# A change to a kernel

A Trainium2 kernel in raw Bass. Each change is traced through the code before it is run; then its result is given, and at the end why.

## The inputs

From the reference program:

~~~python
kernel_name = 'mk_prb_d2_jaxref_r8_95a273'
~~~

The reference program's inputs, by name, type and shape:

~~~text
L0_attn_x: float32 [2, 1024, 256]
L0_attn_W_rvk: float32 [768, 256]
L0_attn_W_out: float32 [256, 256]
L0_attn_time_decay: float32 [256]
L0_attn_time_first: float32 [256]
L0_ffn_Wr: float32 [256, 4]
L0_ffn_br: float32 [4]
L0_ffn_Wg: float32 [4, 256, 1024]
L0_ffn_Wu: float32 [4, 256, 1024]
L0_ffn_Wd: float32 [4, 1024, 256]
L1_attn_block_values: float32 [128, 64, 64, 16]
L1_attn_cols: int32 [128]
L1_attn_rows: int32 [128]
L1_ffn_weight: float32 [256, 256]
L1_ffn_rram_variation: float32 [256, 256]
~~~

## The kernel

This version passes the check below. Parts that the changes do not touch are left out, as marked.

~~~python
from contextlib import ExitStack
import numpy as np
import concourse.bass as bass
from concourse import mybir
F32 = mybir.dt.float32
I32 = mybir.dt.int32
F32R = mybir.dt.float32r
ALU = mybir.AluOpType
ACT = mybir.ActivationFunctionType
AX = mybir.AxisListType
ds = bass.ds
P = 128
BATCH, SEQ, C = 2, 1024, 256
NT = BATCH * SEQ // P
KC = C // P
NE, FF = 4, 1024
KF = FF // P
MT = NT + NE - 1
LOADS = MT + 2
CX = C + 2
LEAD, STAGED = 96, 12
QT = 512
ROUNDS = BATCH * SEQ // QT
NBLK, BS, KS = 128, 64, 16
NROW = SEQ // BS
TAPS = KS // 2
XW = C + KS
HW = XW // 2
HC = C // 2
SUPERS = 4
MACROS = 2 * SUPERS
BW = KS * BS // 2
MW = 2 * BW
TRASH = MACROS * TAPS * 2
RING = 4
TH_X, TH_W, SC_W = 0.33, 0.2, 0.6
EPS = 1e-5
UNIT = 12
EXPS = 6
STATE = 5
RP = 6
def col_of(i):
    b, half, m = i // 8, (i % 8) // 4, i % 4
    return (2 * half + b) * QT + m * P
def build(nc, x, w_rvk, w_out, decay, first, w_r, b_r, w_g, w_u, w_d, blocks, cols, rows, w_t, rram, out):
    x_v = x.rearrange("(i p) c -> p i c", p=P)
    out_v = out.rearrange("(i p) c -> p i c", p=P)
    slots_x = nc.dram_tensor("slots_x", (LOADS * P, CX), F32).ap()
    slots_y = nc.dram_tensor("slots_y", (MT * P, C), F32).ap()
    rows_y = nc.dram_tensor("rows_y", ((NT + 2) * P, C), F32).ap()
    with ExitStack() as ctx:
        place = {}
        def sb(name, shape, dt=F32):
            place[name] = -(-nc.sbuf_base // 32) * 32
            return ctx.enter_context(nc.sbuf_tensor(name, shape, dt))
        def over(name, base, first_col, cols_):
            return nc.alloc_sbuf_tensor_at(name, [P, cols_], F32R, offset=place[base] + 4 * first_col)[:, :]
        def bank(name):
            return ctx.enter_context(nc.psum_tensor(name, [P, 512], F32))
        def sem(name):
            return ctx.enter_context(nc.semaphore(name))
        per_e = 3 * KC * FF
        per_r = 3 * KC * QT
        assert 2 * per_r == per_e and ROUNDS == 4
        big = sb("big", [P, NE * per_e + per_r + STATE * (QT + 1) + 2 * QT])
        up_at, down_at = KC * FF, 2 * KC * FF
# ... lines 67 to 70 left out
        def part(cols_):
            nonlocal at
            at += cols_
            assert at <= NE * per_e
            return big[:, at - cols_:at]
        xc = part(NT * XW).rearrange("p (b i u) -> p b i u", b=BATCH, i=NROW // 2)
        staged = kvr0[:, :, :, :, :].rearrange("p a c q t -> p (a c q t)").rearrange("p (n c) -> p n c", n=STAGED)
        yg_at = at
        yg = part(NT * C).rearrange("p (i c) -> p i c", i=NT)
# ... lines 80 to 83 left out
        xn = big[:, per_e:per_e + NT * CX].rearrange("p (i c) -> p i c", i=NT)
        acc_runs = acc[:, :].rearrange("p (g o) -> p g o", o=BS)
        acc_slots = acc[:, 0:acc_cols].rearrange("p (g w) -> p g w", g=MACROS)
        ring = sb("ring", [P, RING, BW])
        w2 = [w.rearrange("p (h j m) -> p h j m", h=2, j=TAPS)
              for w in (kvr0[:, :, :, :, :].rearrange("p a c q t -> p (a c q t)")[:, 0:2 * MW],
                        ring[:, :, :].rearrange("p n w -> p (n w)"), acc[:, 0:2 * MW], acc[:, 2 * MW:4 * MW])]
        xd = part(BATCH * (NROW // 2) * 3 * HW).rearrange("p (b i q k) -> p b i q k", b=BATCH, i=NROW // 2, q=3)
        w_sum = part((SUPERS - 1) * MW).rearrange("p (s j m) -> p s j m", s=SUPERS - 1, j=TAPS)
        spare = part(MW).rearrange("p (h j o) -> p h j o", h=2, j=TAPS)
        halved = part(2 * MW).rearrange("p (h j q o) -> p h j q o", h=2, j=TAPS, q=2)
        wk = big[:, NE * per_e:]
        opq = wk[:, per_r:per_r + STATE * (QT + 1)].rearrange("p (a t) -> p a t", a=STATE)
# ... lines 97 to 111 left out
        w_at = per_e + NT * CX
        assert w_at + KC * 3 * C <= 2 * per_e
        wrvk_sb = big[:, w_at:w_at + KC * 3 * C].rearrange("p (k c) -> p k c", k=KC)
        wr_sb = sb("wr_sb", [P, KC, NE])
# ... lines 116 to 123 left out
        before = th[:, 0, 0:P]
        after = h[:, 0:P]
# ... lines 126 to 133 left out
        tiles = sb("tiles", [P, LOADS])
        rows_i = sb("rows_i", [P, NBLK], I32)
        cols_i = sb("cols_i", [P, NBLK], I32)
        rc_i = sb("rc_i", [P, 2], I32)
        slot_i = sb("slot_i", [P, NBLK], I32)
        spill = sb("spill", [P, NBLK])
        lower = sb("lower", [P, 1])
        rp_i = sb("rp_i", [P, 2], I32)
        cp_i = sb("cp_i", [P, NBLK], I32)
        own_half = sb("own_half", [P, NBLK])
        srow_i = sb("srow_i", [P, MACROS], I32)
        scol_i = sb("scol_i", [P, MACROS], I32)
# ... lines 146 to 167 left out
        wr_2 = over("wr_2", "big", e2 + NT * P * KC + KC * 3 * C, KC * 2 * NE).rearrange("p (k e) -> p k e", k=KC)
        assert NT * P * KC + KC * 3 * C + KC * 2 * NE <= per_e
        lg = b1[:, 0:64].rearrange("p (i e) -> p i e", e=NE)
        mx = b1[:, 64:80]
# ... lines 172 to 198 left out
        py = bank("py")
# ... lines 200 to 222 left out
        s_tv = sem("s_tv")
        s_wh = sem("s_wh")
        s_wl = sem("s_wl")
        s_lg = sem("s_lg")
        s_sub = sem("s_sub")
        s_el = sem("s_el")
        s_oh = sem("s_oh")
        s_cn = sem("s_cn")
        s_pi = sem("s_pi")
        s_pos = sem("s_pos")
        s_fb = sem("s_fb")
        s_gp = sem("s_gp")
        s_gd = sem("s_gd")
        s_gt = sem("s_gt")
        s_cv = sem("s_cv")
        s_sc = sem("s_sc")
        s_bk = [sem(f"s_bk{n}") for n in range(RING)]
        s_ba = sem("s_ba")
        s_xs = sem("s_xs")
        s_xt = sem("s_xt")
        s_xe = sem("s_xe")
        s_gu = sem("s_gu")
        s_th = sem("s_th")
        s_ha = sem("s_ha")
        s_h = sem("s_h")
        s_tr = sem("s_tr")
        s_ht = sem("s_ht")
        s_y = sem("s_y")
        s_ye = sem("s_ye")
        s_id = sem("s_id")
        s_yt = [sem("s_yt0"), sem("s_yt1")]
        s_st = [sem(f"s_st{n}") for n in range(4)]
        s_ys = [sem("s_ys0"), sem("s_ys1")]
        s_rv = sem("s_rv")
        s_re = sem("s_re")
        s_wk = sem("s_wk")
        s_ex = sem("s_ex")
        s_cu = sem("s_cu")
        s_hs = sem("s_hs")
        s_cab = sem("s_cab")
        s_l1 = sem("s_l1")
        s_gy = [sem(f"s_gy{n}") for n in range(4)]
        s_zz = sem("s_zz")
        s_at = sem("s_at")
        s_e = sem("s_e")
        s_a1 = sem("s_a1")
        s_v1 = sem("s_v1")
        s_q0 = sem("s_q0")
        s_q2 = sem("s_q2")
        s_q1 = sem("s_q1")
        s_nm = sem("s_nm")
        s_ln = sem("s_ln")
        s_lo = sem("s_lo")
        s_xq = sem("s_xq")
        s_w1 = sem("s_w1")
        s_qt = sem("s_qt")
        s_qe = sem("s_qe")
        s_f = sem("s_f")
        s_fa = sem("s_fa")
        s_z1 = sem("s_z1")
        s_za = sem("s_za")
        s_sd2 = sem("s_sd2")
# ... lines 285 to 293 left out
        N_CONST = 21
        WARM_UP = 12
        E3_TURN = 22
        MID = 8
        CHUNKS = 12
        X_TURN = 29
        EXPS_AT = 19
        SOFTMAX_AT = 6
        N_SMALL = 7
        def stepper(s):
            count = [0]
            def step(eng, ins):
                ins.then_inc(s, 1)
                count[0] += 1
                eng.wait_ge(s, count[0])
            return step
        E3_TILE = 9
        ROUND_TILES = 4
        LOOP = 2
        TAIL = LOOP + ROUND_TILES * (ROUNDS - 1)
        MAYBE = MT - 2
        def rest(eng, tile_, finish):
            used = eng.value_load(used_i[0:1, 0:1], min_val=NT, max_val=MT)
            def from_(s):
                if s == MT:
                    return finish(s - 1)
                with eng.If(used > s):
                    tile_(s)
                    from_(s + 1)
                with eng.If(used < s + 1):
                    finish(s - 1)
            from_(MAYBE)
        def skip_counts(eng, pairs_):
            for s_, now, _ in pairs_:
                eng.wait_ge(s_, now)
            for s_, _, more in pairs_:
                eng.sem_inc(s_, more)
        @block.sync
        def _(sp):
            def load_x(n):
                sp.dma_start(x_in[:, 4 * n:4 * n + 4, :], x_v[:, 4 * n:4 * n + 4, :]).then_inc(s_x[n], 16)
# ... lines 335 to 341 left out
            sp.dma_start(dec[:, :], decay).then_inc(s_c, 16)
            sp.dma_start(uv[:, :], first).then_inc(s_c, 16)
            sp.dma_start(rows_i[:, :], rows.partition_broadcast(P)).then_inc(s_c, 16)
            sp.dma_start(cols_i[:, :], cols.partition_broadcast(P)).then_inc(s_c, 16)
# ... lines 346 to 352 left out
            def load_part(e, part_):
                w = big[:, e * per_e:(e + 1) * per_e]
                to = (w[:, 0:up_at], w[:, up_at:down_at], w[:, down_at:])[part_]
                from_ = (w_g, w_u, w_d)[part_][e]
                sp.dma_start(to.rearrange("p (k f) -> p k f", k=KF if part_ == 2 else KC),
                             from_.rearrange("(k p) f -> p k f", p=P)).then_inc(s_we[e], 16)
            def load_chunk(e, part_, q):
                w = big[:, e * per_e:(e + 1) * per_e]
                if part_ == 2:
                    to = w[:, down_at + q * 2 * C:down_at + (q + 1) * 2 * C].rearrange("p (k c) -> p k c", k=2)
                    from_ = w_d[e, q * 2 * P:(q + 1) * 2 * P, :].rearrange("(k p) c -> p k c", p=P)
                else:
                    k, at_ = q // 2, q % 2 * (FF // 2)
                    to = w[:, (up_at if part_ else 0) + k * FF + at_:][:, 0:FF // 2]
                    from_ = (w_u if part_ else w_g)[e, k * P:(k + 1) * P, at_:at_ + FF // 2]
                sp.dma_start(to, from_).then_inc(s_we[e], 16)
            def expert_here(e):
                sp.wait_ge(s_we[e], 16 * (CHUNKS if e else 3))
                sp.sem_inc(s_wt, 1)
            for n in range(RING):
                sp.dma_start(ring[:, n, :], blocks[n]).then_inc(s_bk[n], 16)
            sp.wait_ge(s_xo, NT)
            for q in range(3):
                load_part(0, q)
            sp.wait_ge(s_sc, 16 * NT)
            sp.dma_start(xs[:, :], slots_x[0:P, :]).then_inc(s_xs, 16)
            sp.dma_start(ids[:, 0:2], slots_x[0:P, C:CX].bitcast(I32)).then_inc(s_id, 16)
            full = NBLK // RING
            def refill(n, slot):
                sp.wait_ge(s_ba, n - RING + 1)
                one = blocks[n:n + 1] if isinstance(n, int) else blocks[ds(n, 1)]
                sp.dma_start(ring[:, slot, :], one.rearrange("a p w -> p (a w)")).then_inc(s_bk[slot], 16)
            def refills_with(e, first_turn):
                for m in range(CHUNKS):
                    refill(RING * first_turn + m, m % RING)
                    load_chunk(e, m // 4, m % 4)
            def refills(a_, b_):
                with sp.Fori(a_, b_) as i:
                    for n in range(RING):
                        refill(RING * i + n, n)
            expert_here(0)
            refills(1, 2)
            sp.wait_ge(s_rv, RP * ROUNDS)
            refills_with(1, 2)
            refills(5, 6)
            expert_here(1)
            refills_with(2, 6)
            refills(9, 10)
            expert_here(2)
            refills(10, E3_TURN)
            sp.wait_ge(s_wk, UNIT * KC * (ROUNDS - 1))
            refills_with(NE - 1, E3_TURN)
            expert_here(NE - 1)
            def stage(k):
                sp.wait_ge(s_ys[k % 2], 16 * (k // 2 + 2))
                if k >= STAGED:
                    sp.wait_ge(s_yt[k % 2], 16 * ((k - STAGED) // 2 + 1))
                sp.dma_start(staged[:, k % STAGED, :], slots_y[k * P:(k + 1) * P, :]).then_inc(s_st[k % 4], 16)
            late = [(x1[:, 4 * q:4 * q + 4, :], x_v[:, 4 * q:4 * q + 4, :]) for q in range(4)]
            late += [(to, from_.rearrange("(k p) c -> p k c", p=P))
                     for to, from_ in ((wout_sb, w_out), (wt_sb, w_t), (rr_sb, rram))]
            for n in range(LEAD + RING, NBLK):
                if n % 2 == 0:
                    stage((n - LEAD - RING) // 2)
                refill(n, n % RING)
                q = n - RING * X_TURN
                if q == 0:
                    sp.wait_ge(s_wk, UNIT * 2 * ROUNDS)
                if 0 <= q < len(late):
                    sp.dma_start(*late[q]).then_inc(s_l1, 16)
            for k in range(NT - 2, NT):
                stage(k)
            for n in range(2):
                sp.wait_ge(s_yt[n], 8 * NT)
            sp.wait_ge(s_ba, NBLK)
            for s in range(SUPERS):
                if s == 2:
                    for n in range(2):
                        sp.wait_ge(s_ws[n], 64)
                    for n in range(2):
                        sp.wait_ge(s_yt[n], 16 * ((MT + 1 - n) // 2))
                    for m in range(4):
                        sp.dma_start(yg[:, 4 * m:4 * m + 4, :],
                                     rows_y[4 * m * P:4 * (m + 1) * P, :].rearrange("(i p) c -> p i c", p=P))\
                            .then_inc(s_gy[m], 16)
                    for n in range(2):
                        sp.wait_ge(s_ys[n], 16 * ((MT + 1 - n) // 2 + 1))
                    sp.wait_ge(s_gy[3], 16)
                for half in range(2):
                    for col in range(2):
                        sp.dma_start(w2[s][64 * col:64 * col + 64, half, :, :].rearrange("p j m -> p (j m)"),
                                     acc_slots[64 * half:64 * half + 64, 2 * s + col, :]).then_inc(s_ws[s], 16)
            sp.wait_ge(s_cv, 1)
            many = sp.value_load(pairs_i[0:1, 0:1], min_val=0, max_val=NBLK)
            with sp.If(many > SUPERS):
                sp.wait_ge(s_y, MT)
                with sp.Fori(0, NBLK) as n:
                    sp.wait_ge(s_sp, n + 1)
                    for col in range(2):
                        sp.dma_start(spare[64 * col:64 * col + 64, :, :, :].rearrange("p h j o -> p h (j o)"),
                                     blocks[ds(n, 1)].rearrange("a (h p) w -> (a p) h w", h=2)).then_inc(s_sd2, 16)
            for n in range(NT // 2):
                sp.wait_ge(s_fa, 2 * n + 2)
                sp.dma_start(out_v[:, 2 * n:2 * n + 2, :], x1[:, 2 * n:2 * n + 2, :]).then_inc(s_o, 16)
            sp.wait_ge(s_o, 16 * (NT // 2))
        @block.gpsimd
        def _(g):
# ... lines 460 to 497 left out
                g.wait_ge(s_wh, 2 + c)
                g.tensor_tensor(lo, whole, hi.bitcast(F32), ALU.subtract).then_inc(s_w2, 1)
            g.memset(acc[:, :], 0.0).then_inc(s_az, 1)
            g.wait_ge(s_pi, 1)
            g.wait_ge(s_xo, NT)
            g.wait_ge(s_zf, 32)
            for i in range(NT):
                g.indirect_dma_start(out=slots_x, out_offset=bass.IndirectOffsetOnAxis(ap=pos_i[:, i:i + 1], axis=0),
                                     in_=xn[:, i, :], in_offset=None).then_inc(s_sc, 16)
            g.wait_ge(s_cv, 1)
            g.wait_ge(s_az, 1)
            def add_block(n, place, turn, first_add=False):
                slot = g.value_load(slot_i[0:1, ds(n, 1)], min_val=0, max_val=TRASH)
                g.wait_ge(s_bk[place], 16 * turn)
                if not first_add:
                    g.wait_ge(s_ba, n)
                a = acc_runs[:, ds(slot, TAPS, 2), :]
                g.tensor_tensor(a, a, ring[:, place, :].rearrange("p (j o) -> p j o", j=TAPS), ALU.add)\
                    .then_inc(s_ba, 1)
            for n in range(RING):
                add_block(n, n, 1, first_add=n == 0)
            with g.Fori(1, LEAD // RING) as i:
                for n in range(RING):
                    add_block(RING * i + n, n, i + 1)
            def to_rows(s):
                return bass.IndirectOffsetOnAxis(ap=ids[:, 2 * s:2 * s + 1], axis=0)
            def store_rows(s):
                g.wait_ge(s_id, 16 * (s + 1))
                if s >= 2:
                    g.wait_ge(s_yt[s % 2], 16 * (s // 2))
                g.wait_ge(s_st[s % 4], 16 * (s // 4 + 1))
                g.indirect_dma_start(out=rows_y, out_offset=to_rows(s), in_=staged[:, s % STAGED, :],
                                     in_offset=None).then_inc(s_yt[s % 2], 16)
            def store_drained_rows(s):
                g.wait_ge(s_id, 16 * (s + 1))
                g.wait_ge(s_yt[s % 2], 16 * (s // 2))
                g.wait_ge(s_ye, s + 1)
                g.indirect_dma_start(out=rows_y, out_offset=to_rows(s), in_=y_sb[:, s % 2, :],
                                     in_offset=None).then_inc(s_yt[s % 2], 16)
            assert NBLK - LEAD == 2 * NT
            for s in range(NT):
                store_rows(s)
                for n in range(LEAD + 2 * s, LEAD + 2 * s + 2):
                    add_block(n, n % RING, n // RING + 1)
            for s in range(NT, MT):
                store_drained_rows(s)
            g.wait_ge(s_y, MT)
            g.memset(xc[:, :, :, 0:KS - 1], 0.0).then_inc(s_zz, 1)
        @block.scalar
        def _(a):
            def high(n):
                a.wait_ge(s_tp, n + 1)
                a.activation(x_hi[:, :, col_of(2 * n):col_of(2 * n) + 2 * P].rearrange("p k (t n) -> p k t n", t=2),
                             turned[n % 3][:, :].rearrange("p (t k n) -> p k t n", t=2, k=KC), ACT.Copy)\
                    .then_inc(s_ta, 1)
            def deviation(m):
                a.wait_ge(s_ve, m + 1)
                a.activation(ve[:, 4 * m:4 * m + 4], mv[:, 4 * m:4 * m + 4, 1], ACT.Sqrt, bias=eps[:, 0:1])\
                    .then_inc(s_sd, 1)
            def normal(m):
                a.wait_ge(s_rs, m + 1)
                for i in range(4 * m, 4 * m + 4):
                    a.activation(xn[:, i, 0:C], x_in[:, i, :], ACT.Identity, bias=nmr[:, i:i + 1],
                                 scale=rstd[:, i:i + 1]).then_inc(s_xo, 1)
            a.wait_ge(s_k, 3)
            a.activation(root0[:, :], eps[:, :], ACT.Sqrt).then_inc(s_q2, 1)
            deviation(0)
            normal(0)
            a.wait_ge(s_rw, 16)
            a.activation(wr_2[:, :, 0:NE], wr_sb[:, :, :], ACT.Copy).then_inc(s_wh, 1)
            high(0)
            deviation(1)
            high(1)
            normal(1)
# ... lines 572 to 583 left out
            def piece(j, p, src):
                c, kind = p // 3, p % 3
                a.wait_ge(s_rv, RP * j + p + 1)
                dst = (kvr_loop[:, j - 1] if j else kvr0[:, 0])[:, c, kind, :]
                if kind == 2:
                    a.activation(dst, src[:, :], ACT.Tanh, scale=0.5).then_inc(s_re, 1)
                else:
                    a.activation(dst, src[:, :], ACT.Copy).then_inc(s_re, 1)
            def exps(n, c):
                a.wait_ge(s_wk, UNIT * n + 3)
                a.activation(b2, b1, ACT.Relu).then_inc(s_ex, 1)
                a.activation(b3, b1, ACT.Relu, scale=-1.0).then_inc(s_ex, 1)
                a.wait_ge(s_ex, EXPS * n + 1)
                a.activation(opq[:, 4, 1:QT + 1], b2, ACT.Exp, scale=-1.0).then_inc(s_ex, 1)
                a.wait_ge(s_ex, EXPS * n + 2)
                a.activation(fade, b3, ACT.Exp, scale=-1.0).then_inc(s_ex, 1)
                a.activation(gain, b2, ACT.Exp, scale=-1.0, bias=hs[:, 1, c:c + 1]).then_inc(s_ex, 1)
            def scaled(n, c):
                a.wait_ge(s_wk, UNIT * n + 6)
                a.activation(fade, opq[:, 3, 1:QT + 1], ACT.Copy, scale=cab[:, 1, c:c + 1]).then_inc(s_ex, 1)
            def load_slot_tile(s):
                a.dma_start(xs[:, :], slots_x[ds(s * P, P), :]).then_inc(s_xs, 16)
                a.wait_ge(s_id, s * 16)
                a.dma_start(ids[:, ds(s * 2, 2)], slots_x[ds(s * P, P), C:CX].bitcast(I32)).then_inc(s_id, 16)
            def slot_tile_out(s, par):
                a.wait_ge(s_xt, s + 1)
                a.activation(xs_t[:, par, :, :], py[:, C:C + KC * P].rearrange("p (k n) -> p k n", k=KC), ACT.Copy)\
                    .then_inc(s_xe, 1)
                load_slot_tile(s + 1)
            def half_t(s, f):
                a.wait_ge(s_tr, 2 * s + f + 1)
                a.activation(h_t[:, 4 * f:4 * f + 4, :], pt[0][:, :].rearrange("p (k n) -> p k n", k=4), ACT.Copy)\
                    .then_inc(s_ht, 1)
            def tanh(s, f):
                a.wait_ge(s_gu, 2 * s + f + 1)
                a.activation(th[:, f, :], pg[f][:, :], ACT.Tanh, scale=0.5).then_inc(s_th, 1)
            def y_out(s, par, reuse):
                a.wait_ge(s_y, s + 1)
                a.wait_ge(s_ys[par], reuse + 16)
                a.activation(y_sb[:, par, :], py[:, 0:C], ACT.Copy).then_inc(s_ye, 1)
                a.wait_ge(s_ye, s + 1)
                a.dma_start(slots_y[ds(s * P, P), :], y_sb[:, par, :]).then_inc(s_ys[par], 16)
            def tile(s, par, unit=None, first_tile=False, stored=None, late=None):
                tanh(s, 0)
                if late:
                    scaled(*late)
                if not first_tile:
                    half_t(s - 1, 1)
                slot_tile_out(s + 1, 1 - par)
                tanh(s, 1)
                if unit:
                    exps(*unit)
                if not first_tile:
                    y_out(s - 1, 1 - par, stored)
                half_t(s, 0)
            for n in range(2):
                a.sem_inc(s_ys[n], 16)
            for q in range(RP * ROUNDS):
                if q == SOFTMAX_AT:
# ... lines 643 to 652 left out
            def all_tiles(unit):
                tile(0, 0, unit((1, 1)), first_tile=True)
                tile(1, 1, late=unit((1, 1)), stored=0)
                with a.Fori(0, ROUNDS - 1) as it:
                    for jj in range(ROUND_TILES):
                        u = (it * 2 + (2 + jj // 2), jj // 2)
                        tile(it * ROUND_TILES + (LOOP + jj), (LOOP + jj) % 2,
                             unit(u) if jj % 2 == 0 else None, late=unit(u) if jj % 2 else None,
                             stored=(it * 2 + (LOOP + jj - 1) // 2) * 16)
                for s in range(TAIL, MAYBE):
                    tile(s, s % 2, stored=(s - 1) // 2 * 16)
# ... lines 664 to 676 left out
            def finish(s):
                half_t(s, 1)
                if s >= NT + 2:
                    a.wait_ge(s_yt[s % 2], 16 * (s // 2))
                y_out(s, s % 2, s // 2 * 16)
                a.wait_ge(s_xs, 16 * (s + 3))
# ... lines 683 to 691 left out
            def root(m):
                a.wait_ge(s_v1, m + 1)
                a.activation(ve[:, 4 * m:4 * m + 4], mv[:, 4 * m:4 * m + 4, 1], ACT.Sqrt, bias=eps[:, 0:1])\
                    .then_inc(s_q1, 1)
# ... lines 696 to 711 left out
        def _(t):
            t.wait_ge(s_k, 8)
            def stay_warm(n):
                for _ in range(n):
                    t.matmul(pr[:, 0:P], ident[:, :], ident[:, :], start=True, stop=True)
            stay_warm(WARM_UP)
            def turn_pair(n):
                t.wait_ge(s_xo, 2 * n + 2)
                if n >= 3:
                    t.wait_ge(s_ta, n - 2)
                    t.wait_ge(s_tv, n - 2)
                for tt in range(2):
                    for k in range(KC):
                        q = (tt * KC + k) * P
                        mm = t.transpose(turned[n % 3][:, q:q + P], xn[:, 2 * n + tt, k * P:(k + 1) * P], ident[:, :])
                mm.then_inc(s_tp, 1)
            def piece(j, p, dst):
                c, kind = p // 3, p % 3
                w0 = (2 - kind) * C + c * P
                parts = [(w, src, k) for k in range(KC) for w, src in ((w_hi, x_hi), (w_lo, x_hi), (w_hi, x_lo))]
                for n, (w, src, k) in enumerate(parts):
                    mm = t.matmul(dst[:, :], w[:, k, w0:w0 + P], src[:, k, j * QT:(j + 1) * QT],
                                  start=(n == 0), stop=(n == len(parts) - 1))
                mm.then_inc(s_rv, 1)
            def logits(m, half):
                t.wait_ge(s_ta, 2 * m + half + 1)
                t.wait_ge(s_tv, 2 * m + half + 1)
                for i in range(4 * m + 2 * half, 4 * m + 2 * half + 2):
                    for q, (src, k) in enumerate((src, k) for src in (x_hi, x_lo) for k in range(KC)):
                        mm = t.matmul(py[:, 2 * NE * i:2 * NE * i + 2 * NE], src[:, k, col_of(i):col_of(i) + P],
                                      wr_2[:, k, :], start=(q == 0), stop=(q == 2 * KC - 1))
                if half:
                    mm.then_inc(s_lg, 1)
            def pieces(q0, q1):
                for q in range(q0, q1):
                    if q >= 5:
                        t.wait_ge(s_re, q - 4)
                    else:
                        t.wait_ge(s_w2, 1 + q // 3)
                        t.wait_ge(s_ta, 7 if q == 4 else 2)
                        t.wait_ge(s_tv, 7 if q == 4 else 2)
                    piece(q // RP, q % RP, ring_banks[q % 5])
            turn_pair(0)
# ... lines 755 to 793 left out
            def gate_up(s, par, f, e):
                for dst, w_at in ((pg[f], 0), (pu[f], up_at)):
                    for k in range(KC):
                        mm = t.matmul(dst[:, :], xs_t[:, par, k, :],
                                      big[:, ds(e * per_e + (w_at + k * FF + 512 * f), 512)],
                                      start=(k == 0), stop=(k == KC - 1))
                mm.then_inc(s_gu, 1)
            def turn_h(s, f, first_half=False):
                t.wait_ge(s_h, 2 * s + f + 1)
                if not first_half:
                    t.wait_ge(s_ht, 2 * s + f)
                for k in range(4):
                    q = 4 * f + k
                    mm = t.transpose(pt[0][:, k * P:(k + 1) * P], h[:, q * P:(q + 1) * P], ident[:, :])
                mm.then_inc(s_tr, 1)
            def turn_slots(s, py_free=None):
                t.wait_ge(s_xs, 16 * (s + 1))
                if py_free is not None:
                    t.wait_ge(s_ye, py_free)
                for k in range(KC):
                    mm = t.transpose(py[:, C + k * P:C + (k + 1) * P], xs[:, k * P:(k + 1) * P], ident[:, :])
                mm.then_inc(s_xt, 1)
            def down(s, after_turn=0):
                e = t.value_load(eid_i[0:1, ds(s, 1)], min_val=0, max_val=NE - 1)
                t.wait_ge(s_ht, 2 * s + 2)
                t.wait_ge(s_ye, s)
                t.wait_ge(s_xe, s + 2 + after_turn)
                for k in range(KF):
                    mm = t.matmul(py[:, 0:C], h_t[:, k, :], big[:, ds(e * per_e + (down_at + k * C), C)],
                                  start=(k == 0), stop=(k == KF - 1))
                mm.then_inc(s_y, 1)
            def tile(s, par, first_tile=False, py_free=None):
                e = t.value_load(eid_i[0:1, ds(s, 1)], min_val=0, max_val=NE - 1)
                t.wait_ge(s_wt, e + 1)
                t.wait_ge(s_xe, s + 1)
                if not first_tile:
                    t.wait_ge(s_h, 2 * s - 1)
                gate_up(s, par, 0, e)
                if not first_tile:
                    turn_h(s - 1, 1)
                turn_slots(s + 1, py_free)
                if first_tile:
                    t.wait_ge(s_re, RP * ROUNDS - 1)
                else:
                    t.wait_ge(s_h, 2 * s)
                gate_up(s, par, 1, e)
                if first_tile:
                    t.wait_ge(s_re, RP * ROUNDS)
                else:
                    down(s - 1, after_turn=1)
                turn_h(s, 0, first_half=first_tile)
# ... lines 845 to 847 left out
            t.wait_ge(s_re, RP * ROUNDS - 3)
            tile(0, 0, first_tile=True)
            tile(1, 1)
            with t.Fori(0, ROUNDS - 1) as it:
                for jj in range(ROUND_TILES):
                    tile(it * ROUND_TILES + (LOOP + jj), (LOOP + jj) % 2, py_free=it * ROUND_TILES + (LOOP + jj - 1))
            for s in range(TAIL, MAYBE):
                tile(s, s % 2, py_free=s - 1)
            def attend_x(i):
                t.matmul(eight[i // 2][:, C * (i % 2):C * (i % 2) + C], ident[:, :], x1[:, i, :],
                         start=True, stop=False)
            def attend_t(i):
                for k in range(KC):
                    mm = t.matmul(eight[i // 2][:, C * (i % 2):C * (i % 2) + C], tr[:, k, col_of(i):col_of(i) + P], wout_sb[:, k, :],
                                  start=False, stop=(k == KC - 1))
                mm.then_inc(s_at, 1)
            def attend(i):
                attend_x(i)
                attend_t(i)
            def finish(s):
# ... lines 868 to 871 left out
                turn_h(s, 1)
                attend_x(1)
                attend_x(2)
                down(s)
                attend_t(1)
                attend_t(2)
                m = MT - 1 - s
                if m:
                    skip_counts(t, [(s_xt, s + 2, m), (s_gu, 2 * s + 2, 2 * m), (s_tr, 2 * s + 2, 2 * m), (s_y, s + 1, m)])
                for i in range(3, MID):
                    attend(i)
            rest(t, lambda s: tile(s, s % 2, py_free=s - 1), finish)
            for i in range(MID, NT):
                if i == 8:
                    t.wait_ge(s_ht, 2 * MT)
                if i == 12:
                    t.wait_ge(s_ye, MT)
                    t.wait_ge(s_xe, MT + 1)
                attend(i)
            def dense(i):
                t.wait_ge(s_qe, i + 1)
                if i >= 2:
                    t.wait_ge(s_fa, i - 1)
                dst = four[2 + i % 2][:, 0:C]
                parts = [(k, w) for k in range(KC) for w in (wt_hi, wt_lo)]
                for n, (k, w) in enumerate(parts):
                    mm = t.matmul(dst, xqt_r[:, k, col_of(i):col_of(i) + P],
                                  w[:, k, :], start=(n == 0), stop=(n == 2 * KC - 1))
                mm.then_inc(s_f, 1)
            t.wait_ge(s_zz, 1)
            t.wait_ge(s_ba, NBLK)
            cols_of = [t.value_load(scol_i[0:1, s:s + 1], min_val=0, max_val=NROW // 2 - 1) for s in range(SUPERS)]
            def whole(b, s=0):
                for tap in range(KS):
                    mm = t.matmul(eight[0 if b == 0 else 7][:, 0:C], w2[s][:, tap % 2, tap // 2, :],
                                  xc[:, b, ds(cols_of[s], 1), tap:tap + C].rearrange("p a u -> p (a u)"),
                                  start=(tap == 0), stop=(tap == KS - 1))
                mm.then_inc(s_z1, 1)
            def half_length(out_, w, s, plane):
                for j in range(TAPS):
                    mm = t.matmul(out_, w[:, j, :],
                                  xd[:, :, ds(cols_of[s], 1), plane, j:j + HC].rearrange("p b a u -> p b (a u)"),
                                  start=(j == 0), stop=(j == TAPS - 1))
                mm.then_inc(s_z1, 1)
            t.wait_ge(s_ws[0], 64)
            for b in range(BATCH):
                t.wait_ge(s_ln, (b + 1) * NT // 4)
                t.wait_ge(s_lo, (b + 1) * NT // 4)
                t.wait_ge(s_a1, (b + 1) * NT // 2)
                whole(b)
            t.wait_ge(s_xo2, BATCH)
            for s in range(1, SUPERS):
                t.wait_ge(s_wsum, s)
                half_length(eight[2 * s][:, 0:C].rearrange("p (b u) -> p b u", b=BATCH), w_sum[:, s - 1], s, 2)
                t.wait_ge(s_xd, 2 * BATCH)
                for q in range(2):
                    half_length(eight[2 * s - 1][:, C * q:C * q + C].rearrange("p (b u) -> p b u", b=BATCH),
                                w2[s][:, q, :, :], s, q)
            many = t.value_load(pairs_i[0:1, 0:1], min_val=0, max_val=NBLK)
            with t.If(many > SUPERS):
                t.wait_ge(s_za, 2 * SUPERS)
                t.sem_inc(s_sp, 1)
                with t.Fori(0, NBLK) as n:
                    c = t.value_load(cp_i[0:1, ds(n, 1)], min_val=0, max_val=NROW // 2 - 1)
                    t.wait_ge(s_sm, n * 2 + 2)
                    t.wait_ge(s_sv, n + 1)
                    for tap in range(KS):
                        mm = t.matmul(pt[0][:, :].rearrange("p (b u) -> p b u", b=BATCH),
                                      halved[:, tap % 2, tap // 2, :, :].rearrange("p q o -> p (q o)"),
                                      xc[:, :, ds(c, 1), tap:tap + C].rearrange("p b a u -> p b (a u)"),
                                      start=(tap == 0), stop=(tap == KS - 1))
                    mm.then_inc(s_sp, 1)
# ... lines 944 to 956 left out
        def _(v):
            step = stepper(s_p)
            def moments(m):
                own = range(4 * m, 4 * m + 4)
                v.wait_ge(s_x[m], 16)
                for i in own:
                    ins = v.bn_stats(stats[:, i, :], x_in[:, i, :])
                step(v, ins)
                for i in own:
                    ins = v.bn_aggr(mv[:, i, :], stats[:, i, :])
                ins.then_inc(s_ve, 1)
            def scales(m):
                own = slice(4 * m, 4 * m + 4)
                v.wait_ge(s_sd, m + 1)
                step(v, v.reciprocal(rstd[:, own], ve[:, own]))
                v.scalar_tensor_tensor(out=nmr[:, own], in0=mv[:, own, 0], scalar=-1.0, in1=rstd[:, own],
                                       op0=ALU.mult, op1=ALU.mult).then_inc(s_rs, 1)
            def low(n):
                v.wait_ge(s_ta, n + 1)
                own = slice(col_of(2 * n), col_of(2 * n) + 2 * P)
                v.tensor_tensor(x_lo[:, :, own].rearrange("p k (t n) -> p k t n", t=2),
                                turned[n % 3][:, :].rearrange("p (t k n) -> p k t n", t=2, k=KC),
                                x_hi[:, :, own].bitcast(F32).rearrange("p k (t n) -> p k t n", t=2),
                                ALU.subtract).then_inc(s_tv, 1)
# ... lines 981 to 1000 left out
            step(v, v.tensor_tensor(lg, lg, halves[:, 1], ALU.add))
            step(v, v.tensor_reduce(mx, lg, AX.X, ALU.max))
            step(v, v.tensor_tensor(oh, lg, mx.unsqueeze(2).to_broadcast([P, NT, NE]), ALU.is_ge))
            step(v, v.tensor_tensor_scan(hits, new_token, oh.rearrange(flat), 0.0, ALU.mult, ALU.add))
# ... lines 1005 to 1033 left out
            step(v, v.tensor_scalar(same, key, keyc, None, ALU.is_equal))
            step(v, v.scalar_tensor_tensor(out=odd, in0=slot_i[:, :], scalar=-2.0, in1=rows_i[:, :],
                                           op0=ALU.mult, op1=ALU.add))
            step(v, v.scalar_tensor_tensor(out=tmp, in0=cp_i[:, :], scalar=-2.0, in1=cols_i[:, :],
                                           op0=ALU.mult, op1=ALU.add))
            step(v, v.tensor_scalar(own_half[:, :], tmp, lower[:, 0:1], None, ALU.is_equal))
            step(v, v.scalar_tensor_tensor(out=spill[:, :], in0=tmp, scalar=float(2 * TAPS), in1=odd,
                                           op0=ALU.mult, op1=ALU.add))
            step(v, v.tensor_copy(rows_i[:, :], slot_i[:, :]))
            step(v, v.tensor_tensor(tmp, same, after, ALU.mult))
            step(v, v.tensor_reduce(seenc, tmp, AX.X, ALU.add))
            step(v, v.tensor_scalar(firstc, seenc, 0.0, None, ALU.is_equal))
            v.tensor_scalar(first_b, ones[:, :], firstc, None, ALU.mult).then_inc(s_fb, 1)
            step(v, v.tensor_tensor(tmp, same, iota_r, ALU.mult))
            step(v, v.tensor_reduce(fidx, tmp, AX.X, ALU.max))
            step(v, v.tensor_scalar(fidx, fidx, -1.0, float(P), ALU.mult, ALU.add))
            step(v, v.tensor_scalar(same, iota, fidx, None, ALU.is_equal))
# ... lines 1051 to 1068 left out
            v.wait_ge(s_gt, 1)
            step(v, v.scalar_tensor_tensor(out=tmp, in0=py[:, 256:384], scalar=float(4 * TAPS), in1=spill[:, :],
                                           op0=ALU.mult, op1=ALU.add))
            step(v, v.tensor_scalar(slot_i[:, :], tmp, float(TRASH), None, ALU.min))
            step(v, v.tensor_scalar(tmp, odd, lower[:, 0:1], None, ALU.is_equal))
            step(v, v.scalar_tensor_tensor(out=spill[:, :], in0=py[:, 256:384], scalar=float(SUPERS), in1=tmp,
# ... lines 1075 to 1078 left out
            def wkv(n, j, c, part_, j_static=False):
                kvr = kvr0 if j_static else kvr_loop
                jr = 0 if j_static else j - 1
                kk, vv, tt = (kvr[:, ds(jr, 1), c, q, :].rearrange("p a t -> p (a t)") for q in range(3))
                o_old, o_new = opq[:, 0, 0:QT], opq[:, 0, 1:QT + 1]
                ps_new, qs_new = b3, opq[:, 2, 1:QT + 1]
                add_old, add_new = opq[:, 3, 0:QT], opq[:, 3, 1:QT + 1]
                up_old, up_new = opq[:, 4, 0:QT], opq[:, 4, 1:QT + 1]
                w_b = wv[:, c:c + 1].to_broadcast([P, QT])
                ca = cab[:, 0, c:c + 1]
                tt_ = v.tensor_tensor
                stt = v.scalar_tensor_tensor
                scan = v.tensor_tensor_scan
                pieces = RP * j + 3 * c
                steps = [
                    lambda: v.tensor_copy(opq[:, :, 0:1], carry[:, c, ds(j, 1), :].rearrange("p a q -> p q a")),
                    lambda: scan(o_new, w_b, kk, opq[:, 0, 0:1], ALU.add, ALU.max),
                    lambda: stt(out=b1, in0=o_old, scalar=wv[:, c:c + 1], in1=kk, op0=ALU.add, op1=ALU.subtract),
                    lambda: tt_(add_new, up_new, vv, ALU.mult),
                    lambda: scan(qs_new, up_old, fade, opq[:, 2, 0:1], ALU.add, ALU.mult),
                    lambda: scan(ps_new, add_old, fade, opq[:, 1, 0:1], ALU.add, ALU.mult),
                    lambda: stt(out=b1, in0=qs_new, scalar=ca, in1=gain, op0=ALU.mult, op1=ALU.add),
                    lambda: v.reciprocal(b1, b1),
                    lambda: v.tensor_copy(carry[:, c, ds(j + 2, 1), :].rearrange("p a q -> p q a"),
                                          opq[:, :, QT:QT + 1]),
                    lambda: stt(out=fade, in0=ps_new, scalar=ca, in1=fade, op0=ALU.mult, op1=ALU.add),
                    lambda: stt(out=fade, in0=tt, scalar=1.0, in1=fade, op0=ALU.add, op1=ALU.mult),
                    lambda: stt(out=tr[:, c, ds(j * QT, QT)], in0=fade, scalar=0.5, in1=b1, op0=ALU.mult, op1=ALU.mult),
                ]
                assert len(steps) == UNIT
                waits = {1: [(s_re, pieces + 1)],
                         3: [(s_re, pieces + 2), (s_ex, EXPS * n + 3)],
                         4: [(s_ex, EXPS * n + 4)],
                         6: [(s_ex, EXPS * n + 5), (s_cab, 1)],
                         9: [(s_ex, EXPS * n + 6)],
                         10: [(s_re, pieces + 3)],
                         11: [(s_rv, RP * j + RP)]}
                for q in range(*part_):
                    for s_, val in waits.get(q, []):
                        v.wait_ge(s_, val)
                    v.wait_ge(s_wk, UNIT * n + q)
                    steps[q]().then_inc(s_wk, 1)
            def act_half(s, f):
                v.wait_ge(s_th, 2 * s + f + 1)
                v.scalar_tensor_tensor(out=th[:, f, :], in0=th[:, f, :], scalar=1.0, in1=pu[f][:, :],
                                       op0=ALU.add, op1=ALU.mult).then_inc(s_ha, 1)
                v.wait_ge(s_ha, 2 * s + f + 1)
                v.scalar_tensor_tensor(out=h[:, 512 * f:512 * f + 512], in0=pg[f][:, :], scalar=0.5,
                                       in1=th[:, f, :], op0=ALU.mult, op1=ALU.mult).then_inc(s_h, 1)
            def tile(s, unit=None, part_a=None, part_b=None, j_static=False):
                act_half(s, 0)
                if unit:
                    wkv(*unit, part_a, j_static)
                act_half(s, 1)
                if unit:
                    wkv(*unit, part_b, j_static)
            PARTS = [((0, 3), (3, 6)), ((6, 9), (9, UNIT))]
            wkv(0, 0, 0, (0, UNIT), j_static=True)
            def all_tiles(unit):
                for s in range(LOOP):
                    tile(s, unit((1, 0, 1)), *PARTS[s], j_static=True)
                with v.Fori(0, ROUNDS - 1) as it:
                    for jj in range(ROUND_TILES):
                        tile(it * ROUND_TILES + (LOOP + jj), unit((it * 2 + (2 + jj // 2), it + 1, jj // 2)), *PARTS[jj % 2])
                for s in range(TAIL, MAYBE):
                    tile(s)
            e9 = v.value_load(eid_i[0:1, E3_TILE:E3_TILE + 1], min_val=0, max_val=NE - 1)
            with v.If(e9 > NE - 2):
                wkv(1, 0, 1, (0, UNIT), j_static=True)
                with v.Fori(1, ROUNDS) as j:
                    for c in range(KC):
                        wkv(j * 2 + c, j, c, (0, UNIT))
                all_tiles(lambda u: None)
            with v.If(e9 < NE - 1):
                all_tiles(lambda u: u)
            def finish(s):
                m = MT - 1 - s
                if m:
                    skip_counts(v, [(s_ha, 2 * s + 2, 2 * m), (s_h, 2 * s + 2, 2 * m)])
            rest(v, tile, finish)
            step = stepper(s_e)
            v.wait_ge(s_l1, 16 * 7)
            pos_w, neg_w = th[:, 0, :].rearrange("p (k c) -> p k c", k=KC), th[:, 1, :].rearrange("p (k c) -> p k c", k=KC)
            step(v, v.tensor_scalar(pos_w, wt_sb, TH_W, SC_W, ALU.is_gt, ALU.mult))
            step(v, v.tensor_scalar(neg_w, wt_sb, -TH_W, -SC_W, ALU.is_lt, ALU.mult))
            step(v, v.tensor_tensor(pos_w, pos_w, neg_w, ALU.add))
            step(v, v.tensor_tensor(pos_w, pos_w, rr_sb, ALU.add))
            step(v, v.tensor_scalar(wt_hi, pos_w, -0.5, None, ALU.mult))
            v.scalar_tensor_tensor(out=wt_lo, in0=pos_w, scalar=-0.5, in1=wt_hi.bitcast(F32), op0=ALU.mult,
                                   op1=ALU.subtract).then_inc(s_w1, 1)
            v.wait_ge(s_q0, 1)
            def weight_sum(s):
                v.wait_ge(s_ws[s], 64)
                v.tensor_tensor(w_sum[:, s - 1], w2[s][:, 0, :, :], w2[s][:, 1, :, :], ALU.add).then_inc(s_wsum, 1)
            v.wait_ge(s_y, MT)
            weight_sum(1)
# ... lines 1175 to 1190 left out
            def normalise(m):
                v.wait_ge(s_q1, m + 1)
                own = slice(4 * m, 4 * m + 4)
                step(v, v.reciprocal(rstd[:, own], ve[:, own]))
                v.scalar_tensor_tensor(out=nmr[:, own], in0=mv[:, own, 0], scalar=-1.0, in1=rstd[:, own],
                                       op0=ALU.mult, op1=ALU.mult).then_inc(s_nm, 1)
                for i in (4 * m, 4 * m + 1):
                    v.tensor_scalar(xc[:, i // 8, i % 8, KS - 1:KS - 1 + C], x1[:, i, :], mv[:, i, 0:1],
                                    rstd[:, i:i + 1], ALU.subtract, ALU.mult).then_inc(s_ln, 1)
# ... lines 1200 to 1204 left out
            for b in range(BATCH):
                v.wait_ge(s_lo, 4 * b + 4)
                evens, odds, nexts = (xc[:, b, :, n:n + XW - 2:2] for n in range(3))
                for q, own in enumerate((evens, nexts)):
                    v.tensor_tensor(xd[:, b, :, q, 0:HW - 1], own, odds, ALU.subtract).then_inc(s_xd, 1)
            for s in range(2, SUPERS):
                weight_sum(s)
            def quantise(b):
                v.wait_ge(s_lo, 4 * b + 4)
                src = xc[:, b, :, KS - 1:KS - 1 + C]
                dst = xq[:, 8 * b:8 * b + 8, :]
                step(v, v.tensor_scalar(dst, src, TH_X, None, ALU.is_gt))
                v.scalar_tensor_tensor(out=dst, in0=src, scalar=-TH_X, in1=dst, op0=ALU.is_lt,
                                       op1=ALU.subtract).then_inc(s_xq, 1)
            quantise(0)
            conv_at = [v.value_load(srow_i[0:1, s:s + 1], min_val=0, max_val=NROW // 2 - 1) for s in range(SUPERS)]
            def whole_sum(b):
                v.wait_ge(s_z1, b + 1)
                if b:
                    v.wait_ge(s_za, b)
                rows_ = x1_rows[:, b, ds(conv_at[0], 1), :].rearrange("p a c -> p (a c)")
                v.tensor_tensor(rows_, rows_, eight[0 if b == 0 else 7][:, 0:C], ALU.add).then_inc(s_za, 1)
            def half_sums(s):
                rows_ = x1_rows[:, :, ds(conv_at[s], 1), :].rearrange("p b a (m q) -> p q b (a m)", q=2)
                n = 2 + 3 * (s - 1)
                both = eight[2 * s][:, 0:C].rearrange("p (b m) -> p b m", b=BATCH)
# ... lines 1231 to 1246 left out
            v.wait_ge(s_za, 2 * SUPERS)
            many = v.value_load(pairs_i[0:1, 0:1], min_val=0, max_val=NBLK)
            with v.If(many > SUPERS):
                v.sem_inc(s_sv, 1)
                with v.Fori(0, NBLK) as n:
                    v.wait_ge(s_sd2, n * 32 + 32)
                    for q in range(2):
                        v.tensor_scalar(halved[:, :, :, q, :], spare[:, :, :, :], own_half[:, ds(n, 1)], None, ALU.mult)\
                            .then_inc(s_sm, 1)
                    r = v.value_load(rows_i[0:1, ds(n, 1)], min_val=0, max_val=NROW // 2 - 1)
                    v.wait_ge(s_sp, n + 2)
                    v.wait_ge(s_sv, n + 1)
                    rows_ = x1_rows[:, :, ds(r, 1), :].rearrange("p b a c -> p b (a c)")
                    v.scalar_tensor_tensor(out=rows_, in0=pt[0][:, :].rearrange("p (b u) -> p b u", b=BATCH),
                                           scalar=spill[:, ds(n, 1)], in1=rows_, op0=ALU.mult, op1=ALU.add)\
                        .then_inc(s_sv, 1)
                v.wait_ge(s_sv, NBLK + 1)
            for i in range(NT):
                v.wait_ge(s_f, i + 1)
                v.tensor_tensor(x1[:, i, :], x1[:, i, :], four[2 + i % 2][:, 0:C], ALU.add).then_inc(s_fa, 1)
def kernel(**inputs):
# ... lines 1268 to 1270 left out
    def chunks(v):
        return v.reshape(KC, P).T
# ... lines 1273 to 1292 left out
    args = {k: nc.dram_tensor(k, v.shape, mybir.dt.from_np(v.dtype), kind="ExternalInput").ap()
            for k, v in arrays.items()}
    out = nc.dram_tensor("out", (BATCH * SEQ, C), F32, kind="ExternalOutput").ap()
# ... lines 1296 to 1299 left out
~~~

## The check

Each version is built for the chip and then run in the instruction-level simulator with its race detector on. The run must end, and the outputs must be finite and agree with the reference within bounds. A version can fail by a data race, a semaphore race, a deadlock, NaN or inf, wrong values, a read of memory that it has not written, or a refusal by the build. The simulator fills memory that was never written with NaN and refuses most reads of bytes that still belong to an earlier tile. The race detector takes semaphore waits and drains, with what follows from them, as order. Queue order serves between TensorE's matmuls and transposes, except in the row-tile case below; on another engine it does not order a compute instruction's write after an earlier compute instruction's read, whatever the distance. It also counts as data races, when nothing orders them, two engines on one PSUM bank and 32-partition quadrant, reads included; two matmuls from different row tiles of one tiling mode into one bank and quadrant; and two Pool instructions in which different Q7 cores both read or both write the same 16 partitions, the cores being counted from each operand's start partition. A wait on an engine's compute instruction covers its earlier compute instructions. Most reads of SBUF or PSUM bytes last written under another tensor's name are refused, padding included.

## Change 1, to the kernel above

~~~diff
--- before.py
+++ after.py
@@ -18,7 +18,9 @@
 MT = NT + NE - 1
 LOADS = MT + 2
 CX = C + 2
-LEAD, STAGED = 96, 12
+LEAD, STAGED = 108, 12
+WINDOW = 4
+STAGES = ((0, 4), (4, 8), (8, 12), (12, 14), (14, 15), (15, 16))
 QT = 512
 ROUNDS = BATCH * SEQ // QT
 NBLK, BS, KS = 128, 64, 16
@@ -250,8 +252,9 @@
         s_y = sem("s_y")
         s_ye = sem("s_ye")
         s_id = sem("s_id")
+        s_bd = sem("s_bd")
         s_yt = [sem("s_yt0"), sem("s_yt1")]
-        s_st = [sem(f"s_st{n}") for n in range(4)]
+        s_st = [sem(f"s_st{n}") for n in range(len(STAGES))]
         s_ys = [sem("s_ys0"), sem("s_ys1")]
         s_rv = sem("s_rv")
         s_re = sem("s_re")
@@ -403,28 +406,35 @@
             sp.wait_ge(s_wk, UNIT * KC * (ROUNDS - 1))
             refills_with(NE - 1, E3_TURN)
             expert_here(NE - 1)
-            def stage(k):
-                sp.wait_ge(s_ys[k % 2], 16 * (k // 2 + 2))
-                if k >= STAGED:
-                    sp.wait_ge(s_yt[k % 2], 16 * ((k - STAGED) // 2 + 1))
-                sp.dma_start(staged[:, k % STAGED, :], slots_y[k * P:(k + 1) * P, :]).then_inc(s_st[k % 4], 16)
+            def stage(g):
+                k0, k1 = STAGES[g]
+                for k in range(max(k0, k1 - 2), k1):
+                    sp.wait_ge(s_ys[k % 2], 16 * (k // 2 + 2))
+                    if k >= STAGED:
+                        sp.wait_ge(s_yt[k % 2], 16 * ((k - STAGED) // 2 + 1))
+                sp.dma_start(staged[:, k0 % STAGED:k0 % STAGED + k1 - k0, :],
+                             slots_y[k0 * P:k1 * P, :].rearrange("(n p) c -> p n c", p=P)).then_inc(s_st[g], 16)
             late = [(x1[:, 4 * q:4 * q + 4, :], x_v[:, 4 * q:4 * q + 4, :]) for q in range(4)]
             late += [(to, from_.rearrange("(k p) c -> p k c", p=P))
                      for to, from_ in ((wout_sb, w_out), (wt_sb, w_t), (rr_sb, rram))]
+            refills(E3_TURN + 3, LEAD // RING + 1)
+            for g in range(3):
+                stage(g)
+            before_refill = {LEAD + RING: 3, LEAD + 3 * RING: 4}
             for n in range(LEAD + RING, NBLK):
-                if n % 2 == 0:
-                    stage((n - LEAD - RING) // 2)
-                refill(n, n % RING)
+                if n in before_refill:
+                    stage(before_refill[n])
+                sp.wait_ge(s_bd, n - RING - LEAD + 1)
+                sp.dma_start(ring[:, n % RING, :], blocks[n]).then_inc(s_bk[n % RING], 16)
                 q = n - RING * X_TURN
                 if q == 0:
                     sp.wait_ge(s_wk, UNIT * 2 * ROUNDS)
                 if 0 <= q < len(late):
                     sp.dma_start(*late[q]).then_inc(s_l1, 16)
-            for k in range(NT - 2, NT):
-                stage(k)
+            stage(5)
+            sp.wait_ge(s_bd, NBLK - LEAD)
             for n in range(2):
                 sp.wait_ge(s_yt[n], 8 * NT)
-            sp.wait_ge(s_ba, NBLK)
             for s in range(SUPERS):
                 if s == 2:
                     for n in range(2):
@@ -525,7 +535,9 @@
                 g.wait_ge(s_id, 16 * (s + 1))
                 if s >= 2:
                     g.wait_ge(s_yt[s % 2], 16 * (s // 2))
-                g.wait_ge(s_st[s % 4], 16 * (s // 4 + 1))
+                for n, (k0, _) in enumerate(STAGES):
+                    if s == k0:
+                        g.wait_ge(s_st[n], 16)
                 g.indirect_dma_start(out=rows_y, out_offset=to_rows(s), in_=staged[:, s % STAGED, :],
                                      in_offset=None).then_inc(s_yt[s % 2], 16)
             def store_drained_rows(s):
@@ -534,11 +546,8 @@
                 g.wait_ge(s_ye, s + 1)
                 g.indirect_dma_start(out=rows_y, out_offset=to_rows(s), in_=y_sb[:, s % 2, :],
                                      in_offset=None).then_inc(s_yt[s % 2], 16)
-            assert NBLK - LEAD == 2 * NT
             for s in range(NT):
                 store_rows(s)
-                for n in range(LEAD + 2 * s, LEAD + 2 * s + 2):
-                    add_block(n, n % RING, n // RING + 1)
             for s in range(NT, MT):
                 store_drained_rows(s)
             g.wait_ge(s_y, MT)
@@ -899,7 +908,7 @@
                                   w[:, k, :], start=(n == 0), stop=(n == 2 * KC - 1))
                 mm.then_inc(s_f, 1)
             t.wait_ge(s_zz, 1)
-            t.wait_ge(s_ba, NBLK)
+            t.wait_ge(s_bd, NBLK - LEAD)
             cols_of = [t.value_load(scol_i[0:1, s:s + 1], min_val=0, max_val=NROW // 2 - 1) for s in range(SUPERS)]
             def whole(b, s=0):
                 for tap in range(KS):
@@ -1140,8 +1149,27 @@
                 with v.Fori(0, ROUNDS - 1) as it:
                     for jj in range(ROUND_TILES):
                         tile(it * ROUND_TILES + (LOOP + jj), unit((it * 2 + (2 + jj // 2), it + 1, jj // 2)), *PARTS[jj % 2])
+                first = LEAD
                 for s in range(TAIL, MAYBE):
-                    tile(s)
+                    act_half(s, 0)
+                    if s > TAIL:
+                        late_adds(first)
+                        first += WINDOW
+                    act_half(s, 1)
+                    late_adds(first)
+                    first += WINDOW
+                assert first == NBLK
+            def late_adds(first):
+                for n in range(first, first + WINDOW):
+                    slot = v.value_load(slot_i[0:1, n:n + 1], min_val=0, max_val=TRASH)
+                    v.wait_ge(s_bk[n % RING], 16 * (n // RING + 1))
+                    if n == LEAD:
+                        v.wait_ge(s_ba, LEAD)
+                    else:
+                        v.wait_ge(s_bd, n - LEAD)
+                    a = acc_runs[:, ds(slot, TAPS, 2), :]
+                    v.tensor_tensor(a, a, ring[:, n % RING, :].rearrange("p (j o) -> p j o", j=TAPS), ALU.add)\
+                        .then_inc(s_bd, 1)
             e9 = v.value_load(eid_i[0:1, E3_TILE:E3_TILE + 1], min_val=0, max_val=NE - 1)
             with v.If(e9 > NE - 2):
                 wkv(1, 0, 1, (0, UNIT), j_static=True)
~~~

### Trace

1. Hunks in order.
 - LEAD goes from 96 to 108; WINDOW=4; STAGES has six groups covering rows 0..15.
 - New `s_bd`; `s_st` goes from 4 to 6 semaphores.
 - SP: `stage(g)` moves a group per DMA. `refills(25, 28)` is added. The tail refills wait on `s_bd`. `stage(5)` and a wait on `s_bd` >= 20 replace the old end and its `s_ba` wait.
 - Pool: `store_rows` waits `s_st[n]` at a group's first row, and the tail adds are gone.
 - PE: the wait on `s_ba` becomes `s_bd` >= 20.
 - Vector: tiles TAIL..MAYBE-1 are opened up with `late_adds`, which touches acc, ring, slot_i, s_bk, s_ba and s_bd.

2. Constants. NT=16 and MT=19, so MAYBE=17; TAIL=2+4*3=14. Tiles 14, 15 and 16 give 1+2+2=5 windows of 4, or 20 adds, n=108..127. `assert first == NBLK` gives 108+20=128 and holds.

3. Does every block get loaded once? Initial loads cover 0..3, then `refills(1,2)` 4..7, `refills_with(1,2)` 8..19, `refills(5,6)` 20..23, `refills_with(2,6)` 24..35, `refills(9,10)` 36..39, `refills(10,22)` 40..87, `refills_with(3,22)` 88..99. The new `refills(25,28)` gives 100..111 and the loop 112..127. No gap or repeat. Refill 111 waits `s_ba` >= 108, and Pool adds 0..3 plus `Fori(1, 27)`, n=4..107, which reaches exactly 108.

4. Ring hand-over. For n=108, slot 0: Vector waits `s_bk[0]` >= 16*28, and loads 0,4,...,108 are 28 loads. Refill 112 waits `s_bd` >= 112-4-108+1=1, the completion of add 108. Middle, n=119: the wait is 8, add 115, same slot 3. Last, n=127: the wait is 16, add 123, slot 3; Vector's target is 16*32. One load per slot is in flight at a time, so the Trainium skill's DMA warning about two transfers sharing a semaphore is respected.

5. acc hand-over. Could Vector's add 108 overlap Pool's add 107? `if n == LEAD: v.wait_ge(s_ba, LEAD)` closes it, since `s_ba` reaches 108 only on add 107's completion. Later adds wait `s_bd` >= n-LEAD: n=109 waits 1, n=127 waits 19. The vector page warns that DRAIN does not make a same-engine read after write safe; these waits supply the order.

6. Operand legality. Both inputs of the add are SBUF fp32 starting at partition 0, hence one quadrant, so the hang rule for two SBUF inputs does not apply. The output is in place, element for element. `ds(slot, TAPS, 2)` is the view Pool used. `slot_i` was written by Vector through `step(...)`, which waits on completion, before these value_loads. `late_adds` is defined before `all_tiles` is called, so the closure resolves in both branches.

7. Staging. y_out(k) brings `s_ys[k%2]` to 16*(k//2+2), including the initial sem_inc. Group 0 waits k=2,3: 48 and 48. Rows 0 and 1 are covered because `y_out` waits for the earlier store of its parity. Group 2 waits k=10,11: 112 each. Group 3 (12,14) writes staged slots 0,1, waiting `s_ys` 128 each and `s_yt` 16 each: rows 0 and 1 stored. Group 4 writes slot 2 with `s_yt[0]` >= 32, row 2. Group 5 writes slot 3 with `s_yt[1]` >= 32, row 3. Shapes agree: [P,4,256] against (n p) c -> p n c.

8. Pool side. Rows 1..3 have no `s_st` wait of their own; does row 3 read unlanded data? Row 0's `g.wait_ge(s_st[0], 16)` covers the single DMA of all four rows, and Pool is in order. Rows 4, 8, 12, 14 and 15 wait their own groups. Each `s_st` gets one DMA, so no increments mix.

9. staged overlies kvr0. The first stage DMA follows the SP wait `s_wk` >= 72, past both round-0 units (24). w2[0] overwrites it after `s_yt` >= 128 on both parities, 8 stores each. w2[1] overlies ring and follows `s_bd` >= 20. acc_slots reads follow the same wait, which carries Pool's adds through Vector's `s_ba` wait.

10. Deadlock, first window: tile 14 adds 108..111 after both halves of h. Their refills need only `s_ba` and stand before any stage, so they arrive.

11. Deadlock at 112: Vector stands between act_half(15,0) and act_half(15,1), needing refill 112, which sits behind `stage(3)`: y12, y13 and rows 0 and 1. y13 comes in ScalarE tile 14: down(13) needs `s_ht` 28, `s_ye` 13 and `s_xe` 16, and gate_up(14,1) needs `s_h` 28. All rest on Vector's tile 13. Rows 0 and 1 need Pool past add 107 and group 0. No cycle. At n=116 the `s_wk` >= 96 wait is met, since the last unit is in tile 13.

12. Deadlock at 120: Vector is inside tile 16. Refill 120 sits behind `stage(4)`: y14, `s_ys[0]` >= 144. It comes in ScalarE tile 15: tanh(15,1) needs gate_up(15,1), which needs `s_h` 30; down(14) needs `s_ht` 30 and `s_xe` 17. Tile 14 on Vector gives `s_h` 30. `s_yt[0]` >= 32 needs row 2, in group 0. Closed.

13. Last: blocks 124..127 need `s_bd` 13..16, adds 120..123, issued before act_half(16,1). `stage(5)` needs y15, from tile 16 with `s_h` 32, given by tile 15. ScalarE's finish for s=18 waits `s_yt[0]` >= 144, i.e. row 16's store, behind `s_st[5]`; SP reaches that without anything from finish. Closed.

14. Late loads at n=116..122 into x1, wout and the others. Before, n=116 followed stage(8) and n=122 stage(11). Now all follow stages 0..3 (y up to 13), `s_wk` >= 96 and `s_bd` >= 5. That is a stronger order in each printed wait. The exact placement of x1 is left out.

15. Space: no new SBUF. Semaphores grow by 3; the printed list is below the 256 on the core, of which some are reserved, though the total cannot be formed. Both printed waits on `s_ba` = NBLK are replaced; a further one in the left-out parts of finish or kernel cannot be seen.

16. Weighing. No fault is met. The riskiest new access is Vector's acc add at n=108 after Pool's, closed by `v.wait_ge(s_ba, LEAD)`. The riskiest wait is refill 120 behind `stage(4)`, closed because y14 needs only Vector's tile 14. The forecast is a pass, with residual doubt over left-out lines and register use of the unrolled value_loads.

Verdict before the run: it passes the check (chance of passing: 87 in 100).

### Result

The version passed the check. It also gave the right result on a Trainium2 chip.

## Why change 1 passed

A near version failed with a semaphore race:

~~~text
SemaphoreRace: Pool (I-784) waits for semaphore $159 s_st0 >= 16, which can be met by SP (I-341) (incremented it to 16) and also by SP (I-349) (incremented it to 32): on hardware the wait may pass after either.
~~~

From that version to this one (the hunks that bear on the fault; one other is left out):

~~~diff
--- before.py
+++ after.py
@@ -21,4 +21,5 @@
 LEAD, STAGED = 108, 12
 WINDOW = 4
+STAGES = ((0, 4), (4, 8), (8, 12), (12, 14), (14, 15), (15, 16))
 QT = 512
 ROUNDS = BATCH * SEQ // QT
@@ -254,5 +255,5 @@
         s_bd = sem("s_bd")
         s_yt = [sem("s_yt0"), sem("s_yt1")]
-        s_st = [sem(f"s_st{n}") for n in range(4)]
+        s_st = [sem(f"s_st{n}") for n in range(len(STAGES))]
         s_ys = [sem("s_ys0"), sem("s_ys1")]
         s_rv = sem("s_rv")
@@ -406,19 +407,22 @@
             refills_with(NE - 1, E3_TURN)
             expert_here(NE - 1)
-            def stage(k):
-                sp.wait_ge(s_ys[k % 2], 16 * (k // 2 + 2))
-                if k >= STAGED:
-                    sp.wait_ge(s_yt[k % 2], 16 * ((k - STAGED) // 2 + 1))
-                sp.dma_start(staged[:, k % STAGED, :], slots_y[k * P:(k + 1) * P, :]).then_inc(s_st[k % 4], 16)
+            def stage(g):
+                k0, k1 = STAGES[g]
+                for k in range(max(k0, k1 - 2), k1):
+                    sp.wait_ge(s_ys[k % 2], 16 * (k // 2 + 2))
+                    if k >= STAGED:
+                        sp.wait_ge(s_yt[k % 2], 16 * ((k - STAGED) // 2 + 1))
+                sp.dma_start(staged[:, k0 % STAGED:k0 % STAGED + k1 - k0, :],
+                             slots_y[k0 * P:k1 * P, :].rearrange("(n p) c -> p n c", p=P)).then_inc(s_st[g], 16)
             late = [(x1[:, 4 * q:4 * q + 4, :], x_v[:, 4 * q:4 * q + 4, :]) for q in range(4)]
             late += [(to, from_.rearrange("(k p) c -> p k c", p=P))
                      for to, from_ in ((wout_sb, w_out), (wt_sb, w_t), (rr_sb, rram))]
             refills(E3_TURN + 3, LEAD // RING + 1)
-            for k in range(STAGED):
-                stage(k)
-            before_refill = {LEAD + RING: (STAGED, STAGED + 1), LEAD + 3 * RING: (NT - 2,)}
+            for g in range(3):
+                stage(g)
+            before_refill = {LEAD + RING: 3, LEAD + 3 * RING: 4}
             for n in range(LEAD + RING, NBLK):
-                for k in before_refill.get(n, ()):
-                    stage(k)
+                if n in before_refill:
+                    stage(before_refill[n])
                 sp.wait_ge(s_bd, n - RING - LEAD + 1)
                 sp.dma_start(ring[:, n % RING, :], blocks[n]).then_inc(s_bk[n % RING], 16)
@@ -532,5 +536,7 @@
                 if s >= 2:
                     g.wait_ge(s_yt[s % 2], 16 * (s // 2))
-                g.wait_ge(s_st[s % 4], 16 * (s // 4 + 1))
+                for n, (k0, _) in enumerate(STAGES):
+                    if s == k0:
+                        g.wait_ge(s_st[n], 16)
                 g.indirect_dma_start(out=rows_y, out_offset=to_rows(s), in_=staged[:, s % STAGED, :],
                                      in_offset=None).then_inc(s_yt[s % 2], 16)
~~~

The easiest break was the staging count. Rows 0 to 11 are now staged ahead, with no Pool progress needed between their DMAs. `.then_inc(s_st[g], 16)` keeps it right: `s_st` has `len(STAGES)` semaphores, each takes one DMA, and Pool waits `g.wait_ge(s_st[n], 16)` only at `s == k0`. That completion covers every row of the group.

The near version looped `stage(k)` over `range(STAGED)` with `.then_inc(s_st[k % 4], 16)`. Its message names Pool's wait on `s_st0 >= 16` and SP's I-341 (to 16) and I-349 (to 32), likely `stage(0)` and `stage(4)`. The printed waits between those two are on `s_ys`, so none makes SP wait for Pool's row 0 wait or for the increment of `stage(0)`.

The starting kernel shared four semaphores safely. Before `stage(4)`, refill 107 waited for `s_ba` >= 104, so add 103 was done, and that add followed `store_rows(3)`.

The rule comes from the message: a wait must not be one that either of two increments can meet, unless the one it does not count is ordered after the wait or after the increments it counts. The DMA page supports it with its warning about two DMAs in flight sharing one semaphore.

The trace in hindsight. The forecast was right. Step 8 decided it: "Each s_st gets one DMA, so no increments mix", which is exactly where the near version failed.

Step 14 is false in "a stronger order in each printed wait". At n=116 the old `s_ba` >= 113 implied add 112, after `store_rows(8)` and its wait for `s_yt[0]` >= 64; stages 0 to 3 now ask only 16. The `s_ys[0]` wait did grow, from 96 to 128.

These counts hold on recount: 20 adds, `s_ba` 108, `s_bd` 8 at n=119, `s_yt[0]` 32 for group 4. Steps 14 and 15 leaned on left-out lines. The pass settles their doubts for the simulator; the reported chip run gave the right result.

To carry over. When DMAs that shared rotating semaphores are moved ahead of the waits interleaved between them, check that a later DMA on the same semaphore is still issued only after the consumer's wait for the earlier one or after the earlier one's own increment; if not, check that no wait on that semaphore is one that either of two increments can meet, for example by giving each DMA its own semaphore.
